# A change to a kernel

A Trainium2 kernel in raw Bass for eight cores. Each change is traced through the code before it is run; then its result is given, and at the end why.

## The inputs

From the reference program:

~~~python
kernel_name = 'mk_conv_seq_d1_conv_nchw256_fca91c'
_drawn_inputs = setup_inputs
def setup_inputs(seed: int = 0):
    np.random.seed(seed)
    _w = jnp.asarray
    def _rec_inputs():
        import jax
        import jax.numpy as jnp
        _gk = jax.random.key(seed)
        x = -0.0002091 + 1 * jax.random.normal(jax.random.fold_in(_gk, 1), (32, 256, 56, 56), jnp.float32)
        return x
    x = _rec_inputs()
    def _L0_conv_setup():
        import jax, jax.numpy as jnp
        import numpy as np
        N, C, H, W = (32, 256, 56, 56)
        COUT = 256
        E = 4
        D = 64
        EPS = 1e-05
        def _batchnorm(x, scale, bias):
            m = jnp.mean(x, axis=(0, 2, 3), keepdims=True)
            v = jnp.var(x, axis=(0, 2, 3), keepdims=True)
            xn = (x - m) * jax.lax.rsqrt(v + EPS)
            return xn * scale[None, :, None, None] + bias[None, :, None, None]
        key = jax.random.key(seed)
        ks = jax.random.split(key, 8)
        x = jax.random.normal(ks[0], (N, C, H, W), dtype=jnp.float32)
        dw_w = jax.random.normal(ks[1], (C, 1, 3, 3), dtype=jnp.float32) * 0.1
        bn1_scale = jnp.ones((C,), jnp.float32)
        bn1_bias = jnp.zeros((C,), jnp.float32)
        proj_w = jax.random.normal(ks[2], (D, C), dtype=jnp.float32) * 0.05
        proj_b = jnp.zeros((D,), jnp.float32)
        prototypes = jax.random.normal(ks[3], (E, D), dtype=jnp.float32) * 0.02
        gamma = jnp.array(1.0, jnp.float32)
        expert_w = jax.random.normal(ks[4], (E, COUT, C), dtype=jnp.float32) * 0.05
        bn2_scale = jnp.ones((COUT,), jnp.float32)
        bn2_bias = jnp.zeros((COUT,), jnp.float32)
        return {'x': x, 'dw_w': dw_w, 'bn1_scale': bn1_scale, 'bn1_bias': bn1_bias, 'proj_w': proj_w, 'proj_b': proj_b, 'prototypes': prototypes, 'gamma': gamma, 'expert_w': expert_w, 'bn2_scale': bn2_scale, 'bn2_bias': bn2_bias}
    _L0_conv_all = _L0_conv_setup()
    _L0_conv_in = {k: v for k, v in _L0_conv_all.items() if k in ('dw_w', 'bn1_scale', 'bn1_bias', 'proj_w', 'proj_b', 'prototypes', 'gamma', 'expert_w', 'bn2_scale', 'bn2_bias', )}
    del _L0_conv_all
    return {
        "x": x,
        "L0_conv_dw_w": _L0_conv_in["dw_w"],
        "L0_conv_bn1_scale": _L0_conv_in["bn1_scale"],
        "L0_conv_bn1_bias": _L0_conv_in["bn1_bias"],
        "L0_conv_proj_w": _L0_conv_in["proj_w"],
        "L0_conv_proj_b": _L0_conv_in["proj_b"],
        "L0_conv_prototypes": _L0_conv_in["prototypes"],
        "L0_conv_gamma": _L0_conv_in["gamma"],
        "L0_conv_expert_w": _L0_conv_in["expert_w"],
        "L0_conv_bn2_scale": _L0_conv_in["bn2_scale"],
        "L0_conv_bn2_bias": _L0_conv_in["bn2_bias"],
    }
def setup_inputs(seed=0):
    import zlib
    import numpy as np
    out = dict(_drawn_inputs(seed))
    spreads = {'L0_conv_bn1_scale': (1.0, 0.2),
     'L0_conv_bn1_bias': (0.0, 0.1),
     'L0_conv_proj_b': (0.0, 0.676),
     'L0_conv_bn2_scale': (1.0, 0.2),
     'L0_conv_bn2_bias': (0.0, 0.1)}
    factors = {}
    for name, (base, spread) in spreads.items():
        noise = np.random.default_rng([zlib.crc32(name.encode()), seed]).standard_normal(out[name].shape)
        drawn = base * np.exp(spread * noise) if base else spread * noise
        out[name] = jnp.asarray(drawn.astype(out[name].dtype))
    for name, factor in factors.items():
        out[name] = (out[name] * factor).astype(out[name].dtype)
    return out
~~~

## The kernel

This version passes the check below. Parts that the changes do not touch are left out, as marked.

~~~python
from contextlib import ExitStack
import numpy as np
import concourse.bass as bass
from concourse import mybir
fp32 = mybir.dt.float32
bf16 = mybir.dt.bfloat16
ALU = mybir.AluOpType
ACT = mybir.ActivationFunctionType
AX = mybir.AxisListType
N, C, H, W = 32, 256, 56, 56
E, D, COUT = 4, 64, 256
EPS = 1e-5
CORES = 8
OWN = COUT // CORES
P = 128
G = C // P
PIX = N * H * W
TAPS = 9
SIDE = 8
POS = SIDE * SIDE
HALO = 2
GRID = H // SIDE
GRID_ROW = GRID * N
COLS = GRID * GRID_ROW
DOWN = COLS - GRID_ROW
SUB = COLS // 4
# ... lines 27 to 69 stand in the diff
ALL_TILES = PIX // P
SENT_TILES = POS * SENT // P
TILES = 8
TILES_OF = [2, 6] + [TILES] * (SENT_TILES // TILES - 1)
SENT_UNITS = len(TILES_OF)
# ... lines 75 to 77 left out
CV_SLOTS = 3
EXPERT_COLS = E * OWN
COLUMNS = EXPERT_COLS + D + E
TILE_AT = BANK // 2
FLUSHES = 16
FLUSH_PAIRS = PAIRS // FLUSHES
BLOCK_ENDS = [33, 65, 84, 93, UNITS]
PIECES = 16
PIECE_TILES = ALL_TILES // PIECES
PIECE = PIECE_TILES * OWN
R_SLOTS, RING_SLOTS, LATE_SLOTS = 5, 4, 5
EARLY = R_SLOTS + LATE_SLOTS
# ... lines 90 to 92 left out
POOL_SCALES = PE_PIECES[5:]
OTHER_PIECES = [i for i in range(PIECES) if i not in PE_PIECES]
FIRST_HALF = PIECE_TILES // 2
OTHER_PARTS = [(0, 0, FIRST_HALF), (0, FIRST_HALF, PIECE_TILES)] + [(i, 0, PIECE_TILES) for i in OTHER_PIECES[1:]]
# ... lines 97 to 103 stand in the diff
MIXED = ALL_TILES * OWN
LATE_AT = PROD_SIZE + MIXED
KEPT_AT = TAPS_SIZE + X_SIZE + PLACE // 2
ARENA = max(KEPT_AT + KEPT_SIZE, LATE_AT + LATE_SLOTS * PIECE)
RING = STAGE_SLOTS * COLS
# ... lines 109 to 114 stand in the diff
    conv = nc.dram_tensor("conv_scratch", (PAIRS, G * POS, SENT), fp32, kind="Internal").ap()
    conv_kept_dram = nc.dram_tensor("conv_of_last_columns", (PAIRS, G * POS, KEPT), fp32, kind="Internal").ap()
    conv_pixels = conv.rearrange("p (g o) q -> p g (o q)", g=G)
    kept_pixels = conv_kept_dram.rearrange("p (g o) q -> p g (o q)", g=G)
    kept_by_position = conv_kept_dram.rearrange("p o q -> o p q")
    ctx = ExitStack()
    with ctx:
        def sb(name, shape, dt=fp32):
            return ctx.enter_context(nc.sbuf_tensor(name, shape, dt))
# ... lines 124 to 135 stand in the diff
        prod = arena[:, 0:SQ_AT].rearrange("p (t e o) -> p t e o", t=TILES, e=E)
        squares = arena[:, SQ_AT:PROD_SIZE].rearrange("p (t d) -> p t d", d=D)
        ring = sb("taps_then_conv_then_y_then_x_own", [P, RING])
        stage = ring[:, :].rearrange("p (s q) -> p s q", s=STAGE_SLOTS)
        y = ring[:, 0:CV_SLOTS * G * TILES * P].rearrange("p (s g q) -> p s g q", s=CV_SLOTS, g=G)
# ... lines 141 to 143 left out
        def kept_columns(first, count=1):
            where, at = (kept_first, first) if first < KEPT_FIRST else (kept_second, first - KEPT_FIRST)
            return where[:, at:at + count]
        def x_res(i):
            slot = i % X_PLACES
            where, at = (resid, slot) if slot < R_SLOTS else (ring, slot - EARLY)
            if R_SLOTS <= slot < EARLY:
                where, at = arena[:, LATE_AT:ARENA], slot - R_SLOTS
            return where[:, at * PIECE:(at + 1) * PIECE].rearrange("p (t o) -> p t o", o=OWN)
# ... lines 153 to 156 left out
        masks = sb("term_of_partition", [P, TERMS])
        tap_terms = sb("tap_terms", [P, C], bf16)
        weights = sb("experts_projection_linear", [P, G, COLUMNS])
# ... lines 160 to 172 left out
        constant = sb("constant_of_distance", [P, E])
# ... lines 174 to 177 left out
        spread = sb("var_about_channel_mean", [P, PAIRS])
        half_mean = sb("mean_of_half_everywhere", [P, P])
        half_col = sb("mean_of_half", [P, G])
        all_mean = sb("mean_of_all_everywhere", [P, P])
        bn1 = sb("bn1_params", [P, 2, G])
        bn2 = sb("bn2_params", [P, 2, OWN])
        mean1, aff1 = sb("mean1", [P, G]), sb("affine1", [P, 2, G])
        var1, root1, inv1, tmp1 = (sb(f"{n}1", [P, G]) for n in ("var_eps", "root", "inverse", "newton"))
# ... lines 186 to 198 left out
        psum = [ctx.enter_context(nc.psum_tensor(f"psum{i}", [P, 4 * BANK], fp32)) for i in range(2)]
        scaled_piece = psum[1][:, 0:PIECE].rearrange("p (t o) -> p t o", o=OWN)
        scale_again = psum[1][:, 4 * BANK - OWN:]
        def unit_psum(u):
            return psum[u % 2][:, 0:TILES_OF[u] * TILE_AT].rearrange("p (t c) -> p t c", c=TILE_AT)
        def part_with(p):
            block, i = p // BLOCK_PAIRS + 1, p % BLOCK_PAIRS
# ... lines 206 to 216 stand in the diff
        placed, placed_act, placed_dve = sem("placed"), sem("placed_kept_by_act"), sem("placed_kept_by_dve")
        patch_in = [sem(f"patch_loaded{i}") for i in range(X_SLOTS)]
# ... lines 219 to 226 stand in the diff
        var_ready, root_ready, norm_ready = sem("var_ready"), sem("root_ready"), sem("norm_ready")
        step_done = sem("vector_step_done")
        cv_in = [sem(f"conv_loaded{i}") for i in range(CV_SLOTS)]
        y_ready, unit_done, squared = sem("y_ready"), sem("unit_done"), sem("squared")
        summed_q, beyond_ready, exp_ready, gated = sem("q_summed"), sem("beyond_ready"), sem("exp_ready"), sem("gated")
        kept_copied, kept_out = sem("kept_copied"), sem("kept_stored")
        x_res_in = [sem(f"x_own_loaded{i}") for i in range(X_PLACES)]
        shifted, scaled, scaled_pool, summed = sem("x_shifted"), sem("mixture_scaled"), sem("mixture_scaled_by_pool"), sem("summed")
        split_done = sem("shift_split")
        out_ready, out_ready_pe = sem("out_ready"), sem("out_ready_of_pe_pieces")
        evacuated_half = sem("first_half_of_pe_piece_evacuated")
# ... lines 238 to 277 stand in the diff
                sp.dma_start(proto_d[:, :], protoT).then_inc(params_in, 16)
                sp.dma_start(proj_bias[:, :], projb.rearrange("(p a) -> p a", a=1)).then_inc(params_in, 16)
                sp.dma_start(gam[:, 0:1], gamma.partition_broadcast(P)).then_inc(params_in, 16)
                sp.dma_start(weights[:, :, 0:EXPERT_COLS], experts.rearrange("(g p) n -> p g n", g=G)).then_inc(params_in, 16)
                sp.dma_start(weights[:, :, EXPERT_COLS:EXPERT_COLS + D],
                             projT.rearrange("(g p) n -> p g n", g=G)).then_inc(params_in, 16)
                for i, v in enumerate((bn1s, bn1b)):
                    sp.dma_start(bn1[:, i, :], v.rearrange("(g p) -> p g", g=G)).then_inc(params_in, 16)
                for i, v in enumerate((bn2s, bn2b)):
                    sp.dma_start(bn2[:, i, :], v.partition_broadcast(P)).then_inc(params_in, 16)
            for p in range(PAIRS):
# ... lines 289 to 297 stand in the diff
            sp.wait_ge(kept_copied, PAIRS)
            def load_conv(u):
                pixels, first = (conv_pixels, 0) if u < SENT_UNITS else (kept_pixels, SENT_TILES)
                sp.dma_start(y[:, u % CV_SLOTS, :, 0:TILES_OF[u] * P],
                             pixels[:, :, (TILE_FROM[u] - first) * P:(TILE_FROM[u + 1] - first) * P]
                             ).then_inc(cv_in[u % CV_SLOTS], 16)
            def load_own(i):
                sp.dma_start(x_res(i), x_own[:, i * PIECE:(i + 1) * PIECE].rearrange("p (t o) -> p t o", o=OWN)
# ... lines 306 to 308 left out
            for u in range(UNITS - CV_SLOTS):
                sp.wait_ge(unit_done, u + 1)
                load_conv(u + CV_SLOTS)
                if u % 2 == 0 and u // 2 < FLUSHES:
                    first = u // 2 * FLUSH_PAIRS
                    sp.dma_start(kept_by_position[:, first:first + FLUSH_PAIRS], kept_columns(first, FLUSH_PAIRS)
                                 ).then_inc(kept_out, 16)
                if u == 2 * FLUSHES:
                    sp.wait_ge(kept_out, 16 * FLUSHES)
                if u in OWN_AT:
                    load_own(OWN_AT.index(u))
            sp.wait_ge(unit_done, UNITS)
            for i in range(EARLY, X_PLACES):
                load_own(i)
            for i in OUT_ORDER:
                if i in PE_PIECES:
                    sp.wait_ge(out_ready_pe, PE_PIECES.index(i) + 1)
                    sp.dma_start(out[:, i * PIECE:(i + 1) * PIECE], mixed[:, i * PIECE:(i + 1) * PIECE]
                                 ).then_inc(out_stored, 16)
                for n, (j, first, end) in enumerate(OTHER_PARTS):
                    if i == j:
                        part = slice(i * PIECE + first * OWN, i * PIECE + end * OWN)
                        sp.wait_ge(out_ready, n + 1)
                        sp.dma_start(out[:, part], mixed[:, part]).then_inc(out_stored, 16)
                if i + X_PLACES < PIECES:
                    load_own(i + X_PLACES)
            sp.wait_ge(out_stored, 16 * (len(PE_PIECES) + len(OTHER_PARTS)))
        @block.tensor
# ... lines 337 to 376 stand in the diff
            fold = psum[1][:, 3 * BANK:4 * BANK]
            for g in range(G):
                nc.tensor.matmul(fold[:, g * E:(g + 1) * E], proj_rows[:, g * P:(g + 1) * P], linear[:, :],
                                 start=True, stop=True)
            nc.tensor.matmul(fold[:, G * E:(G + 1) * E], ones[:, :], from_bias_sq[:, :],
                             start=True, stop=True).then_inc(folded, 1)
            pe.wait_ge(aggregated, PAIRS)
            nc.tensor.matmul(psum[0][:, 0:PAIRS], half_mean[:, :], mv1[:, :, 0], start=True, stop=True).then_inc(averages, 1)
            nc.tensor.matmul(psum[1][:, 0:G], mv1[:, :, 0], half_col[:, :], start=True, stop=True).then_inc(averages, 1)
            pe.wait_ge(centred, 1)
            nc.tensor.matmul(psum[1][:, BANK:BANK + G], spread[:, :], half_col[:, :], start=True, stop=True).then_inc(averages, 1)
            pe.wait_ge(fold_copied, 1)
            for u in range(UNITS):
                pe.wait_ge(y_ready, G * (u + 1))
                if u >= 2:
                    pe.wait_ge(gated, u - 1)
                for t in range(TILES_OF[u]):
                    for g in range(G):
                        done = nc.tensor.matmul(unit_psum(u)[:, t, 0:COLUMNS], y[:, u % CV_SLOTS, g, t * P:(t + 1) * P],
                                                weights[:, g, :], start=g == 0, stop=g == G - 1)
                done.then_inc(unit_done, 1)
            pe.wait_ge(aggregated, PAIRS + 1)
            nc.tensor.matmul(psum[1][:, BANK:BANK + OWN], all_mean[:, :], mv2[:, :, 0], start=True, stop=True).then_inc(averages, 1)
            pe.wait_ge(centred, 2)
            nc.tensor.matmul(psum[1][:, 0:OWN], all_mean[:, :], spread2[:, :], start=True, stop=True).then_inc(averages, 1)
            pe.wait_ge(ident_ready, 1)
            for k, i in enumerate(PE_PIECES):
                pe.wait_ge(x_res_in[i % X_PLACES], 16 * (i // X_PLACES + 1))
                first = 0
                for bank, n in enumerate(BANK_TILES):
# ... lines 407 to 410 left out
                    nc.tensor.matmul(psum[0][:, bank * BANK:bank * BANK + n * OWN], ident[:, :],
                                     x_res(i)[:, first:first + n].rearrange("p t o -> p (t o)"), start=True, stop=False)
                    first += n
                if i in POOL_SCALES:
                    pe.wait_ge(scaled_pool, POOL_SCALES.index(i) + 1)
# ... lines 416 to 418 left out
                first = 0
                for bank, n in enumerate(BANK_TILES):
                    there = psum[0][:, bank * BANK:bank * BANK + n * OWN]
                    at = i * PIECE_TILES + first
                    nc.tensor.matmul(there, ident[:, :], mixed[:, at * OWN:(at + n) * OWN], start=False, stop=False)
                    done = nc.tensor.matmul(there, term_ones[:, :], shift_terms[:, 0:n, :].rearrange("p t o -> p (t o)"),
                                            start=False, stop=True)
                    first += n
                    if bank % 2:
# ... lines 428 to 463 stand in the diff
                own = x_res(i)[:, first:end]
                nc.gpsimd.tensor_tensor(own, own, aff2[:, 1, :].unsqueeze(1).broadcast_to([P, end - first, OWN]),
                                        ALU.add).then_inc(shifted, 1)
            for part in OTHER_PARTS:
                shift(*part)
                k = OTHER_PIECES.index(part[0])
                if k in (5, 7):
                    piece = mixture[:, POOL_SCALES[(k - 5) // 2] * PIECE_TILES:(POOL_SCALES[(k - 5) // 2] + 1) * PIECE_TILES, :]
                    nc.gpsimd.tensor_tensor(piece, piece, aff2[:, 0, :].unsqueeze(1).broadcast_to([P, PIECE_TILES, OWN]),
# ... lines 473 to 494 stand in the diff
                    act.wait_ge(conv_measured, p - STAGE_SLOTS + 1)
                nc.scalar.activation(stage[:, p % STAGE_SLOTS].rearrange("p (j q) -> p j q", q=SUB),
                                     psum[p % 2][:, :].rearrange("p (j q) -> p j q", q=BANK)[:, :, 0:SUB],
# ... lines 498 to 505 stand in the diff
            def make_y(u):
                s = u % CV_SLOTS
                act.wait_ge(cv_in[s], 16 * (u // CV_SLOTS + 1))
                for g in range(G):
# ... lines 510 to 528 left out
            for term, part in enumerate((shift_high[:, 0], shift_high[:, 1], shift_rest[:, 1])):
                own = slice(term * TERM_AT, (term + 1) * TERM_AT)
                done = nc.scalar.activation(shift_terms[own], part[own].unsqueeze(1).broadcast_to([TERM_AT, BANK_TILES[0], OWN]),
                                            ACT.Copy)
            done.then_inc(shift_ready, 1)
            def relu(i):
                for n, (j, first, end) in enumerate(OTHER_PARTS):
                    if i == j:
                        act.wait_ge(summed, n + 1)
                        part = mixed[:, i * PIECE + first * OWN:i * PIECE + end * OWN]
                        nc.scalar.activation(part, part, ACT.Relu).then_inc(out_ready, 1)
            def relu_of_pe(i):
                k = PE_PIECES.index(i)
                split, rest = i * PIECE + BANK_TILES[0] * OWN, BANK_TILES[1] * OWN
                act.wait_ge(pe_summed, 2 * k + 1)
                nc.scalar.activation(mixed[:, i * PIECE:split], psum[0][:, 0:BANK_TILES[0] * OWN], ACT.Relu)
                nc.scalar.activation(mixed[:, split:split + rest], psum[0][:, BANK:BANK + rest], ACT.Relu).then_inc(evacuated_half, 1)
                act.wait_ge(pe_summed, 2 * k + 2)
                nc.scalar.activation(mixed[:, split + rest:(i + 1) * PIECE].rearrange("p (j q) -> p j q", q=rest),
                                     psum[0][:, 2 * BANK:].rearrange("p (j q) -> p j q", q=BANK)[:, :, 0:rest],
# ... lines 549 to 554 left out
        @block.vector
        def _(dve):
            steps = [0]
            def step(instruction):
                instruction.then_inc(step_done, 1)
# ... lines 560 to 567 stand in the diff
            step(nc.vector.tensor_tensor(tap_rest[:, 0], tap_rows, tap_high[:, 0], ALU.subtract))
            step(nc.vector.tensor_copy(tap_high[:, 1], tap_rest[:, 0]))
            nc.vector.tensor_tensor(tap_rest[:, 1], tap_rest[:, 0], tap_high[:, 1], ALU.subtract)
            step(nc.vector.tensor_scalar(tap_chosen[:, 0], tap_high[:, 0], masks[:, 0:1], None, ALU.mult))
            step(nc.vector.scalar_tensor_tensor(tap_chosen[:, 1], tap_high[:, 1], masks[:, 1:2], tap_chosen[:, 0], ALU.mult, ALU.add))
            nc.vector.scalar_tensor_tensor(tap_terms[:, :], tap_rest[:, 1], masks[:, 2:3], tap_chosen[:, 1], ALU.mult, ALU.add
                                           ).then_inc(terms_ready, 1)
# ... lines 575 to 585 stand in the diff
                dve.wait_ge(params_in, 16 * N_PARAMS)
                step(nc.vector.tensor_scalar(from_bias[:, :], proto_d[:, :], proj_bias[:, 0:1], None, ALU.subtract))
                nc.vector.tensor_scalar(linear[:, :], from_bias[:, :], -2.0, None, ALU.mult)
# ... lines 589 to 593 left out
                for h in range(2):
                    own = slice(h * POS, (h + 1) * POS)
                    nc.vector.memset(half_mean[own, own], 1.0 / POS)
                    nc.vector.memset(half_col[own, h:h + 1], 1.0 / POS)
                nc.vector.memset(all_mean[:, :], 1.0 / P)
                step(nc.vector.memset(term_ones[:, :], 0.0))
                for term in range(TERMS):
                    nc.vector.memset(term_ones[term * TERM_AT:term * TERM_AT + 1, :], 1.0)
            for p in range(PAIRS):
                if p + AHEAD < PAIRS:
                    copy_beside(p + AHEAD)
                dve.wait_ge(conv_kept, p + 1)
                for j in range(COLS // SUB):
                    done = nc.vector.bn_stats(st1[:, p % STAGE_SLOTS, 6 * j:6 * (j + 1)],
                                              stage[:, p % STAGE_SLOTS, j * SUB:(j + 1) * SUB])
                done.then_inc(conv_measured, 1)
# ... lines 610 to 630 left out
            nc.vector.tensor_copy(constant[:, :], fold[:, G * E:(G + 1) * E]).then_inc(fold_copied, 1)
            dve.wait_ge(aggregated, PAIRS)
# ... lines 633 to 640 left out
            def measure(count):
                done = None
                for b, k in to_measure[:count]:
                    first, end = blocks[b]
                    done = nc.vector.bn_stats(st2[:, k, b].rearrange("p h s -> p (h s)"),
# ... lines 646 to 676 left out
            for o in range(OWN):
                done = nc.vector.bn_aggr(mv2[:, o, :], st2[:, o // 2, :, o % 2, :])
            done.then_inc(aggregated, 1)
            dve.wait_ge(aggregated, PAIRS + 1)
            dve.wait_ge(averages, 4)
            about_mean(2, off2[:, :], off2_sq[:, :], spread2[:, :], mv2, psum[1][:, BANK:BANK + OWN])
            step(nc.vector.tensor_copy(mean2[:, :], psum[1][:, BANK:BANK + OWN]))
            dve.wait_ge(averages, 5)
            normalise(2, psum[1][:, 0:OWN], mean2[:, :], var2[:, :], root2[:, :], inv2[:, :], tmp2[:, :], aff2, bn2)
            dve.wait_ge(norm_ready, 2)
            step(nc.vector.tensor_copy(scale_again, aff2[:, 0, :]))
            rows = slice(0, TERMS * TERM_AT)
            step(nc.vector.tensor_copy(shift_high[:, 0], aff2[rows, 1, :]))
            step(nc.vector.tensor_tensor(shift_rest[:, 0], aff2[rows, 1, :], shift_high[:, 0], ALU.subtract))
            step(nc.vector.tensor_copy(shift_high[:, 1], shift_rest[:, 0]))
            nc.vector.tensor_tensor(shift_rest[:, 1], shift_rest[:, 0], shift_high[:, 1], ALU.subtract).then_inc(split_done, 1)
            def every_tile(count):
                return scale_again.unsqueeze(1).broadcast_to([P, count, OWN])
            for k, (i, first, end) in enumerate(OTHER_PARTS):
# ... lines 696 to 698 left out
                own = mixture[:, i * PIECE_TILES + first:i * PIECE_TILES + end, :]
                step(nc.vector.tensor_tensor(scaled_piece[:, first:end], own, every_tile(end - first), ALU.mult))
                dve.wait_ge(shifted, k + 1)
# ... lines 702 to 714 stand in the diff
    for term in range(TERMS):
        at[:, term * TAPS:(term + 1) * TAPS, term] = 1.0
    return at.reshape(P, TERMS)
def kernel(**inputs):
    import concourse.bacc as bacc
    from concourse.bass_utils import run_bass_kernel_spmd
    arr = {k.replace("L0_conv_", ""): np.asarray(v) for k, v in inputs.items()}
    x = arr["x"]
    padded = np.pad(x, ((0, 0), (0, 0), (1, 1), (1, 1))).reshape(N, G, P, H + 2, W + 2).transpose(2, 1, 3, 4, 0)
    ends = SIDE * (GRID - 1) + 1
    patches = np.stack([padded[:, :, r:r + ends:SIDE, c:c + ends:SIDE] for r, c in BASE], axis=1)
    last_row = np.stack([padded[:, :, H, c:c + ends:SIDE] for c in reversed(range(SIDE))], axis=1)
    last_col = np.stack([np.pad(padded, ((0, 0), (0, 0), (0, SIDE), (0, 0), (0, 0)))[:, :, r:r + ends:SIDE, W]
                         for r in LAST_COL_ROWS], axis=1)
    by_patch = x.reshape(N, C, GRID, SIDE, GRID, SIDE).transpose(1, 3, 5, 2, 4, 0).reshape(C, POS, COLS)
    by_patch = np.concatenate([by_patch[:, :, :SENT].reshape(C, -1), by_patch[:, :, SENT:].reshape(C, -1)],
                              axis=1).reshape(C, ALL_TILES, P)
    taps = np.zeros((ROW_GROUPS, 32, C), arr["dw_w"].dtype)
    for term in range(TERMS):
        taps[:, term * TAPS:(term + 1) * TAPS] = arr["dw_w"].reshape(G, P, TAPS).transpose(2, 1, 0).reshape(TAPS, C)
    shared = {
        "x": patches.reshape(PAIRS, POS, G, COLS), "x_last_row": last_row.reshape(PAIRS, SIDE, G, GRID_ROW),
        "x_last_col": last_col.reshape(PAIRS, len(LAST_COL_ROWS), G * GRID, N),
# ... lines 738 to 766 left out
~~~

## The check

Each version is built for the chip and then run in the instruction-level simulator with its race detector on. The run must end, and the outputs must be finite and agree with the reference within bounds. A version can fail by a data race, a semaphore race, a deadlock, NaN or inf, wrong values, a read of memory that it has not written, or a refusal by the build. The simulator fills memory that was never written with NaN and refuses most reads of bytes that still belong to an earlier tile.

## Change 1, to the kernel above

~~~diff
--- before.py
+++ after.py
@@ -27,43 +27,53 @@
 PAIRS = C // 2
 X_SLOTS, STAGE_SLOTS = 4, 4
 BANK = 512
-TOP = [(r, c) for c in reversed(range(SIDE)) for r in range(HALO)]
+CORNER = [(1, 1), (0, 1), (0, 0), (1, 0)]
 LEFT = [(r, c) for c in range(HALO) for r in range(HALO, SIDE)]
+TOP = [(r, c) for r in range(HALO) for c in reversed(range(HALO, SIDE))]
 INNER = [(r, c) for r in range(HALO, SIDE) for c in range(HALO, SIDE)]
 QUAD = P // 4
-BASE = TOP + LEFT + INNER
-SOURCE = BASE[:QUAD]
-BELOW_AT, BASE_AT, BESIDE_AT = 0, QUAD, 3 * QUAD
-CORNER_FROM, CORNER_AT, CORNER_STEP = len(TOP) - 4, QUAD // 2, 4
-UNUSED = (-1, -1)
-WINDOW = [(r + SIDE, c) for r, c in TOP] + [UNUSED] * (QUAD - CORNER_AT) + BASE + [(r, c + SIDE) for r, c in SOURCE]
-for _i, (_r, _c) in enumerate(TOP[CORNER_FROM:]):
-    WINDOW[CORNER_AT + _i * CORNER_STEP] = (_r + SIDE, _c + SIDE)
-LAST_ROW = slice(BELOW_AT, BELOW_AT + len(TOP), 2)
-LAST_COL = slice(SOURCE.index((0, 0)), SOURCE.index((SIDE - 1, 0)) + 1)
-BESIDE_LAST_COL = slice(BESIDE_AT + LAST_COL.start, BESIDE_AT + LAST_COL.stop)
-CORNER_LAST_ROW = slice(WINDOW.index((SIDE, SIDE + 1)), QUAD, 2 * CORNER_STEP)
-CORNER_LAST_COL = slice(WINDOW.index((SIDE, SIDE)), QUAD, CORNER_STEP)
-LAST_COL_ROWS = [r for r, c in SOURCE[LAST_COL]] + [r for r, c in WINDOW[CORNER_LAST_COL]]
-_USED = [w for w in WINDOW if w != UNUSED and max(w) < SIDE + HALO]
-assert len(WINDOW) == P and BELOW_AT + len(TOP) == CORNER_AT and len(BASE) == POS
+BASE = CORNER + LEFT + TOP + INNER
+BELOW = [(r + SIDE, c) for r, c in BASE[:QUAD]]
+BESIDE = [(r, c + SIDE) for r, c in BASE[:QUAD // G]]
+AROUND = BELOW + BESIDE + [(r + SIDE, c) for r, c in BESIDE]
+BELOW_ROWS, BESIDE_AT, CORNER_AT = 2 * QUAD, 2 * QUAD, 3 * QUAD
+def rows_of(first, count):
+    return slice(G * first, G * (first + count))
+ACROSS = SIDE - HALO
+LAST_ROWS = [(slice(0, ACROSS), rows_of(AROUND.index((SIDE, SIDE - 1)), ACROSS)),
+             (slice(ACROSS, SIDE), rows_of(AROUND.index((SIDE, 1)), HALO))]
+CORNER_LAST_ROW = rows_of(AROUND.index((SIDE, SIDE + 1)), HALO)
+BESIDE_LAST_COL = rows_of(AROUND.index((0, SIDE)), SIDE)
+LAST_CORNER = rows_of(AROUND.index((SIDE, SIDE)), 1)
+LAST_COL_ROWS = list(range(SIDE)) + [SIDE]
+_USED = BASE + [w for w in AROUND if max(w) < SIDE + HALO]
+assert len(BASE) == len(AROUND) == POS and len(CORNER + LEFT) == QUAD // G
 assert set(_USED) == {(r, c) for r in range(SIDE + HALO) for c in range(SIDE + HALO)} and len(_USED) == len(set(_USED))
-assert WINDOW[LAST_ROW] == [(SIDE, c) for c in reversed(range(SIDE))] and all(c == 0 for r, c in SOURCE[LAST_COL])
-assert WINDOW[CORNER_LAST_ROW] == [(SIDE, SIDE + 1), (SIDE, SIDE)] and all(c == SIDE for r, c in WINDOW[CORNER_LAST_COL])
+assert [w for _, rows in LAST_ROWS for w in AROUND[rows.start // G:rows.stop // G]] == [(SIDE, c) for c in reversed(range(SIDE))]
+assert AROUND[CORNER_LAST_ROW.start // G:CORNER_LAST_ROW.stop // G] == [(SIDE, SIDE + 1), (SIDE, SIDE)]
+assert AROUND[BESIDE_LAST_COL.start // G:BESIDE_LAST_COL.stop // G] == [(r, SIDE) for r in range(SIDE)]
 TERMS = 3
 ROW_GROUPS = 4
 GROUP_ROWS = TERMS * TAPS
-PLACE = POS // ROW_GROUPS * P
-BLOCK_PAIRS = 8
-BLOCK_CH = 2 * BLOCK_PAIRS
+BLOCK_PAIRS = 4
+BLOCK_CH = G * BLOCK_PAIRS
 BLOCKS = PAIRS // BLOCK_PAIRS
-AT_ONCE = 16
-PARTS = POS // AT_ONCE
-OF_GROUP = AT_ONCE // ROW_GROUPS
-PART_COLS = OF_GROUP * BLOCK_CH
+PARTS = G
+PART_COPIES = 3
+PART_PAIRS = [1, 2]
 AHEAD = 2
-PART_PAIRS = [i for i in range(BLOCK_PAIRS) if i % 3][:PARTS]
 PREPARE_AT = 4
+OF_PATCH = POS // ROW_GROUPS
+OF_BOTTOM = HALO * SIDE // ROW_GROUPS
+OF_RIGHT = SIDE - HALO
+PLACED_AT = [0, OF_PATCH, OF_PATCH + OF_BOTTOM]
+PLACED = OF_PATCH + OF_BOTTOM + OF_RIGHT
+def placed_by(group):
+    bottom = POS - HALO * SIDE + OF_BOTTOM * group
+    return ([(o, BASE) for o in range(OF_PATCH * group, OF_PATCH * (group + 1))]
+            + [(o, AROUND) for o in range(bottom, bottom + OF_BOTTOM)]
+            + [(SIDE * r + SIDE - HALO + group, AROUND) for r in range(OF_RIGHT) if group < HALO])
+PLACE = PLACED * P + 2
 KEPT = 192
 KEPT_FIRST = 88
 SENT = COLS - KEPT
@@ -97,7 +107,7 @@
 OUT_ORDER = [0, 1, 2, 3, 4, 5, 6, 7, 8, 10, 9, 12, 11, 13, 14, 15]
 BANK_TILES = [13, 12, 12, 12]
 TERM_AT = 32
-TAPS_SIZE = 2 * BLOCK_CH * POS
+TAPS_SIZE = 2 * BLOCK_PAIRS * 2 * G * POS
 X_SIZE = X_SLOTS * 2 * COLS
 KEPT_SIZE = KEPT_FIRST * KEPT
 PROD_SIZE = TILES * (EXPERT_COLS + D)
@@ -109,6 +119,8 @@
 RESID_KEPT = (PAIRS - KEPT_FIRST) * KEPT
 assert CV_SLOTS * G * TILES * P <= RING and RING_SLOTS * PIECE <= RING and RESID_KEPT + STAGE_SLOTS * 24 <= R_SLOTS * PIECE
 assert sum(BANK_TILES) == PIECE_TILES and max(BANK_TILES) * OWN <= BANK and PAIRS % FLUSHES == KEPT_FIRST % FLUSH_PAIRS == 0
+EDGE_SIZE = X_SLOTS * GRID * N
+assert KEPT_AT + KEPT_SIZE + EDGE_SIZE <= ARENA and PLACED * BLOCK_PAIRS <= BANK - SUB
 assert TILE_FROM[-1] == ALL_TILES and SENT_TILES * P == POS * SENT
 def build(nc, x, x_last_row, x_last_col, taps, term_masks, taps_place, bn1s, bn1b, proj, projT, projb, protoT, gamma,
           experts, bn2s, bn2b, x_own, out):
@@ -124,12 +136,14 @@
         def sem(name):
             return ctx.enter_context(nc.semaphore(name))
         arena = sb("taps_x_kept_then_mixture", [P, ARENA])
-        taps_at = arena[:, 0:TAPS_SIZE].rearrange("p (b c o) -> p b c o", b=2, o=POS)
+        taps_at = arena[:, 0:TAPS_SIZE].rearrange("p (b i a h o) -> p b i a h o", b=2, i=BLOCK_PAIRS, a=2, h=G)
         x_all = arena[:, TAPS_SIZE:TAPS_SIZE + X_SIZE]
-        x_ring = x_all.rearrange("p (s h q) -> p s h q", s=X_SLOTS, h=2)
+        x_ring = x_all.rearrange("p (s a q) -> p s a q", s=X_SLOTS, a=2)
         x_rows = x_all.rearrange("p (s y q) -> p s y q", s=X_SLOTS, q=GRID_ROW)
-        place = arena[:, TAPS_SIZE + X_SIZE:KEPT_AT].bitcast(bf16).rearrange("p (i k) -> p i k", k=P)
+        place = arena[:, TAPS_SIZE + X_SIZE:KEPT_AT].bitcast(bf16)
         kept_first = arena[:, KEPT_AT:KEPT_AT + KEPT_SIZE].rearrange("p (c q) -> p c q", q=KEPT)
+        edge = (arena[:, KEPT_AT + KEPT_SIZE:KEPT_AT + KEPT_SIZE + EDGE_SIZE]
+                .rearrange("p (s y n) -> p s y n", s=X_SLOTS, n=N))
         mixed = arena[:, PROD_SIZE:LATE_AT]
         mixture = mixed.rearrange("p (t o) -> p t o", o=OWN)
         SQ_AT = TILES * EXPERT_COLS
@@ -206,11 +220,17 @@
             return (block, PART_PAIRS.index(i)) if block < BLOCKS and i in PART_PAIRS else None
         def parts_by(p):
             return sum(part_with(q) is not None for q in range(p + 1))
-        def part_places(block, part):
-            return taps_at[:, block % 2, :, AT_ONCE * part:AT_ONCE * (part + 1)].rearrange("p c (g i) -> p c g i", g=ROW_GROUPS)
-        def part_psum(half, at):
-            return (psum[half].rearrange("p (g q) -> p g q", q=BANK)[:, :, at:at + PART_COLS]
-                    .rearrange("p g (i c) -> p c g i", i=OF_GROUP))
+        def copy_part(copy, block, part, half, placed_by_it):
+            to = taps_at[:, block % 2]
+            there = psum[half].rearrange("p (g q) -> p g q", q=BANK)[:, :, SUB:SUB + PLACED * BLOCK_PAIRS]
+            there = there.rearrange("p g (n i) -> p i g n", i=BLOCK_PAIRS)
+            bottom = POS - HALO * SIDE
+            copy(to[:, :, 0, part].rearrange("p i (g n) -> p i g n", g=ROW_GROUPS),
+                 there[:, :, :, 0:OF_PATCH]).then_inc(placed_by_it, 1)
+            copy(to[:, :, 1, part, bottom:].rearrange("p i (g n) -> p i g n", g=ROW_GROUPS),
+                 there[:, :, :, PLACED_AT[1]:PLACED_AT[2]]).then_inc(placed_by_it, 1)
+            copy(to[:, :, 1, part, 0:bottom].rearrange("p i (r c) -> p i c r", c=SIDE)[:, :, SIDE - HALO:],
+                 there[:, :, 0:HALO, PLACED_AT[2]:]).then_inc(placed_by_it, 1)
         place_in, taps_in, params_in = sem("place_loaded"), sem("taps_loaded"), sem("params_loaded")
         terms_ready = sem("tap_terms_ready")
         fold_ready, folded, fold_copied = sem("fold_ready"), sem("folded"), sem("fold_copied")
@@ -219,8 +239,9 @@
         halo_in = [sem(f"halo_loaded{i}") for i in range(X_SLOTS)]
         corner_in = [sem(f"corner_loaded{i}") for i in range(X_SLOTS)]
         cleared, cleared_pool, below_copied = sem("outside_cleared"), sem("outside_cleared_by_pool"), sem("below_copied")
-        below_copied_pool = sem("below_copied_by_pool")
-        beside_copied = sem("beside_copied")
+        beside_copied, corner_copied = sem("beside_copied"), sem("corner_copied")
+        edge_in = [sem(f"last_column_loaded{i}") for i in range(X_SLOTS)]
+        taps_cleared = sem("taps_outside_cleared")
         conv_done, conv_kept, conv_measured = sem("conv_done"), sem("conv_kept"), sem("conv_measured")
         conv_out = [sem(f"conv_stored{i}") for i in range(STAGE_SLOTS)]
         aggregated, averages, centred = sem("aggregated"), sem("averages"), sem("centred")
@@ -238,40 +259,36 @@
         ident_cleared, ident_ready, pe_summed, shift_ready = sem("identity_cleared"), sem("identity_ready"), sem("summed_by_pe"), sem("shift_terms_ready")
         out_stored = sem("out_stored")
         N_PARAMS = 10
-        HALO_LOADS, CORNER_LOADS = 16 * 4, 16 * 2
+        HALO_LOADS, CLEARS = 16 * 3, 3
         def wait_cleared(engine, p):
             if p < X_SLOTS // 2:
                 engine.wait_ge(cleared, p + 1)
             elif p < X_SLOTS:
-                engine.wait_ge(cleared_pool, p + 1 - X_SLOTS // 2)
-        def load_corner(queue, p):
+                engine.wait_ge(cleared_pool, CLEARS * (p + 1 - X_SLOTS // 2))
+        def load_last_corner(queue, p):
             s = p % X_SLOTS
-            for h in range(2):
-                queue.dma_start(x_rows[CORNER_AT:QUAD:CORNER_STEP, s, h * GRID:(h + 1) * GRID - 1, 0:GRID_ROW - N],
-                             x[p, CORNER_FROM:len(TOP), h].rearrange("o (y q) -> o y q", q=GRID_ROW)[:, 1:, N:]
-                             ).then_inc(corner_in[s], 16)
-        def load_corner_ends(queue, p):
-            s, across = p % X_SLOTS, len(TOP) // 2
-            queue.dma_start(x_ring[CORNER_LAST_ROW, s, :, DOWN:COLS - N], x_last_row[p, across - 2:across, :, N:]).then_inc(halo_in[s], 16)
-            queue.dma_start(x_rows[CORNER_LAST_COL, s, :, GRID_ROW - N:], x_last_col[p, SIDE:]).then_inc(halo_in[s], 16)
+            queue.dma_start(x_ring[LAST_CORNER, s, 1, COLS - N:],
+                            x_last_col[p, SIDE].rearrange("(h y) n -> h y n", h=G)[:, GRID - 1]).then_inc(corner_in[s], 16)
         def load_last(queue, p):
             s = p % X_SLOTS
-            queue.dma_start(x_ring[LAST_ROW, s, :, DOWN:], x_last_row[p]).then_inc(halo_in[s], 16)
-            queue.dma_start(x_rows[BESIDE_LAST_COL, s, :, GRID_ROW - N:], x_last_col[p, 0:SIDE]).then_inc(halo_in[s], 16)
+            for given, rows in LAST_ROWS:
+                queue.dma_start(x_ring[rows, s, 1, DOWN:], x_last_row[p, given].rearrange("c h q -> (c h) q")).then_inc(halo_in[s], 16)
+            queue.dma_start(edge[BESIDE_LAST_COL, s].rearrange("p y n -> p (y n)"),
+                            x_last_col[p, 0:SIDE].rearrange("r (h y) n -> (r h) (y n)", h=G)).then_inc(edge_in[s], 16)
+            queue.dma_start(x_ring[CORNER_LAST_ROW, s, 1, DOWN:COLS - N],
+                            x_last_row[p, ACROSS:, :, N:].rearrange("c h q -> (c h) q")).then_inc(halo_in[s], 16)
         block = ctx.enter_context(nc.Block())
         @block.sync
         def _(sp):
             def load_patch(p):
-                sp.dma_start(x_ring[BASE_AT:BESIDE_AT, p % X_SLOTS], x[p]).then_inc(patch_in[p % X_SLOTS], 16)
+                sp.dma_start(x_ring[:, p % X_SLOTS, 0], x[p].rearrange("o h q -> (o h) q")).then_inc(patch_in[p % X_SLOTS], 16)
             sp.dma_start(tap_rows, taps).then_inc(taps_in, 16)
             sp.dma_start(masks[:, :], term_masks).then_inc(taps_in, 16)
-            load_patch(0)
             sp.dma_start(place, taps_place).then_inc(place_in, 16)
-            for p in range(1, X_SLOTS):
+            for p in range(X_SLOTS):
                 load_patch(p)
-            for p in range(X_SLOTS):
+            for p in range(AHEAD, X_SLOTS):
                 wait_cleared(sp, p)
-                load_corner_ends(sp, p)
                 load_last(sp, p)
             with nc.allow_non_contiguous_dma(reason="small parameters, once"):
                 sp.dma_start(proj_rows[:, :], proj).then_inc(params_in, 16)
@@ -289,9 +306,10 @@
                 if p + X_SLOTS < PAIRS:
                     sp.wait_ge(conv_done, p + 1)
                     load_patch(p + X_SLOTS)
-                    load_last(sp, p + X_SLOTS)
                 sp.wait_ge(conv_kept, p + 1)
                 sp.dma_start(conv[p], stage[:, p % STAGE_SLOTS, 0:SENT]).then_inc(conv_out[p % STAGE_SLOTS], 16)
+                if p + X_SLOTS < PAIRS:
+                    load_last(sp, p + X_SLOTS)
             for stored in conv_out:
                 sp.wait_ge(stored, 16 * (PAIRS // STAGE_SLOTS))
             sp.wait_ge(conv_measured, PAIRS)
@@ -337,40 +355,43 @@
         def _(pe):
             pe.wait_ge(place_in, 16)
             pe.wait_ge(terms_ready, 1)
-            def place_part(block, part, half, at):
-                for i in range(AT_ONCE):
-                    i, group = divmod(i, ROW_GROUPS)
-                    rows, to = slice(32 * group, 32 * group + GROUP_ROWS), group * BANK + at + i * BLOCK_CH
-                    done = nc.tensor.matmul(psum[half][:, to:to + BLOCK_CH], place[rows, OF_GROUP * part + i, :],
-                                            tap_terms[rows, block * BLOCK_CH:(block + 1) * BLOCK_CH], start=True, stop=True)
+            def place_part(block, part, half):
+                for n in range(PLACED):
+                    for group in range(ROW_GROUPS):
+                        if n < len(placed_by(group)):
+                            rows, to = slice(32 * group, 32 * group + GROUP_ROWS), group * BANK + SUB + n * BLOCK_PAIRS
+                            at = 2 + n * P - part
+                            done = nc.tensor.matmul(psum[half][:, to:to + BLOCK_PAIRS],
+                                                    place[rows, at:at + P],
+                                                    tap_terms[rows, block * BLOCK_CH + part:(block + 1) * BLOCK_CH:G],
+                                                    start=True, stop=True)
                 return done
             for part in range(PARTS):
-                half, i = divmod(part, PARTS // 2)
-                done = place_part(0, part, half, i * PART_COLS)
-                if i == PARTS // 2 - 1:
-                    done.then_inc(placed, 1)
-            pe.wait_ge(placed_act, PARTS // 2)
-            pe.wait_ge(placed_dve, PARTS // 2)
+                place_part(0, part, part).then_inc(placed, 1)
+            pe.wait_ge(placed_act, PART_COPIES)
+            pe.wait_ge(placed_dve, PART_COPIES)
             for p in range(PAIRS):
                 s, block = p % X_SLOTS, p // BLOCK_PAIRS
                 if p >= 2:
                     pe.wait_ge(conv_kept, p - 1)
                     if part_with(p - 2):
-                        pe.wait_ge(placed_act, PARTS // 2 + parts_by(p - 2))
+                        pe.wait_ge(placed_act, PART_COPIES * (1 + parts_by(p - 2)))
                 if p % BLOCK_PAIRS == 0:
-                    pe.wait_ge(placed_act, PARTS // 2 + parts_by(p - 1))
-                pe.wait_ge(below_copied, p + 1)
-                pe.wait_ge(below_copied_pool, p + 1)
-                pe.wait_ge(beside_copied, p + 1)
-                pe.wait_ge(halo_in[s], HALO_LOADS * (p // X_SLOTS + 1))
-                pe.wait_ge(corner_in[s], CORNER_LOADS * (p // X_SLOTS + 1))
-                for j in range(COLS // SUB):
-                    for h in range(2):
-                        done = nc.tensor.matmul(psum[p % 2][h * POS:(h + 1) * POS, j * BANK:j * BANK + SUB],
-                                                taps_at[:, block % 2, 2 * (p % BLOCK_PAIRS) + h, :],
-                                                x_ring[:, s, h, j * SUB:(j + 1) * SUB], start=True, stop=True)
+                    pe.wait_ge(placed_act, PART_COPIES * (1 + parts_by(p - 1)))
+                pe.wait_ge(patch_in[s], 16 * (p // X_SLOTS + 1))
+                for a in range(2):
+                    if a == 1:
+                        pe.wait_ge(below_copied, p + 1)
+                        pe.wait_ge(beside_copied, 2 * (p + 1))
+                        pe.wait_ge(corner_copied, p + 1)
+                        pe.wait_ge(halo_in[s], HALO_LOADS * (p // X_SLOTS + 1))
+                        pe.wait_ge(corner_in[s], 16 * (p // X_SLOTS + 1))
+                    for j in range(COLS // SUB):
+                        done = nc.tensor.matmul(psum[p % 2][:, j * BANK:j * BANK + SUB],
+                                                taps_at[:, block % 2, p % BLOCK_PAIRS, a].rearrange("p h o -> p (h o)"),
+                                                x_ring[:, s, a, j * SUB:(j + 1) * SUB], start=a == 0, stop=a == 1)
                 if part_with(p):
-                    done = place_part(*part_with(p), p % 2, SUB)
+                    done = place_part(*part_with(p), p % 2)
                 done.then_inc(conv_done, 1)
             pe.wait_ge(conv_kept, PAIRS)
             pe.wait_ge(fold_ready, 1)
@@ -428,36 +449,41 @@
                         done.then_inc(pe_summed, 1)
         @block.gpsimd
         def _(pool):
+            nc.gpsimd.memset(taps_at[:, :, :, 1].rearrange("p b i h o -> p (b i) (h o)"), 0.0).then_inc(taps_cleared, 1)
+            pool.wait_ge(taps_cleared, 1)
             for i in range(X_SLOTS // 2, X_SLOTS):
-                nc.gpsimd.memset(x_ring[0:QUAD, i], 0.0)
-                nc.gpsimd.memset(x_rows[BESIDE_AT:P, i, :, GRID_ROW - N:], 0.0).then_inc(cleared_pool, 1)
-                pool.wait_ge(cleared_pool, i + 1 - X_SLOTS // 2)
+                done = CLEARS * (i - X_SLOTS // 2)
+                nc.gpsimd.memset(edge[BESIDE_AT:CORNER_AT, i], 0.0).then_inc(cleared_pool, 1)
+                pool.wait_ge(cleared_pool, done + 1)
+                nc.gpsimd.memset(x_ring[0:BELOW_ROWS, i, 1, DOWN:], 0.0).then_inc(cleared_pool, 1)
+                pool.wait_ge(cleared_pool, done + 2)
+                nc.gpsimd.memset(x_ring[CORNER_AT:P, i, 1, DOWN:], 0.0).then_inc(cleared_pool, 1)
+                pool.wait_ge(cleared_pool, done + CLEARS)
             nc.gpsimd.memset(ident[:, :], 0.0).then_inc(ident_cleared, 1)
             pool.wait_ge(ident_cleared, 1)
             nc.gpsimd.affine_select(out=ident[:, :], in_=ident[:, :], compare_op=ALU.not_equal, fill=1.0, base=0,
                                     pattern=[[-1, P]], channel_multiplier=1).then_inc(ident_ready, 1)
-            def copy_below(p):
+            def copy_corner(p):
                 if p >= AHEAD + 1:
                     pool.wait_ge(kept_copied, p - AHEAD)
-                wait_cleared(pool, p)
-                pool.wait_ge(patch_in[p % X_SLOTS], 16 * (p // X_SLOTS + 1))
-                nc.gpsimd.tensor_copy(x_ring[BELOW_AT:BELOW_AT + len(TOP), p % X_SLOTS, 1, 0:DOWN],
-                                      x_ring[BASE_AT:BASE_AT + len(TOP), p % X_SLOTS, 1, GRID_ROW:]).then_inc(below_copied_pool, 1)
+                pool.wait_ge(beside_copied, 2 * (p + 1))
+                nc.gpsimd.tensor_copy(x_ring[CORNER_AT:P, p % X_SLOTS, 1, 0:DOWN],
+                                      x_ring[BESIDE_AT:CORNER_AT, p % X_SLOTS, 1, GRID_ROW:]).then_inc(corner_copied, 1)
             for p in range(X_SLOTS):
                 wait_cleared(pool, p)
-                load_corner(pool, p)
+                load_last_corner(pool, p)
             pool.wait_ge(ident_ready, 1)
             for p in range(AHEAD):
-                copy_below(p)
-                pool.wait_ge(below_copied_pool, p + 1)
+                copy_corner(p)
+                pool.wait_ge(corner_copied, p + 1)
             for p in range(PAIRS):
                 if p + AHEAD < PAIRS:
-                    copy_below(p + AHEAD)
-                    pool.wait_ge(below_copied_pool, p + AHEAD + 1)
+                    copy_corner(p + AHEAD)
+                    pool.wait_ge(corner_copied, p + AHEAD + 1)
                 pool.wait_ge(conv_kept, p + 1)
                 nc.gpsimd.tensor_copy(kept_columns(p)[:, 0], stage[:, p % STAGE_SLOTS, SENT:COLS]).then_inc(kept_copied, 1)
                 if p + X_SLOTS < PAIRS:
-                    load_corner(pool, p + X_SLOTS)
+                    load_last_corner(pool, p + X_SLOTS)
             pool.wait_ge(split_done, 1)
             def shift(i, first, end):
                 pool.wait_ge(x_res_in[i % X_PLACES], 16 * (i // X_PLACES + 1))
@@ -473,22 +499,25 @@
                                             ALU.mult).then_inc(scaled_pool, 1)
         @block.scalar
         def _(act):
+            for p in range(AHEAD):
+                wait_cleared(act, p)
+                load_last(act, p)
             def copy_below(p):
-                wait_cleared(act, p)
                 act.wait_ge(patch_in[p % X_SLOTS], 16 * (p // X_SLOTS + 1))
-                nc.scalar.activation(x_ring[BELOW_AT:BELOW_AT + len(TOP), p % X_SLOTS, 0, 0:DOWN],
-                                     x_ring[BASE_AT:BASE_AT + len(TOP), p % X_SLOTS, 0, GRID_ROW:], ACT.Copy
-                                     ).then_inc(below_copied, 1)
+                nc.scalar.activation(x_ring[0:BELOW_ROWS, p % X_SLOTS, 1, 0:DOWN],
+                                     x_ring[0:BELOW_ROWS, p % X_SLOTS, 0, GRID_ROW:], ACT.Copy).then_inc(below_copied, 1)
+            def by_act(to, given):
+                return nc.scalar.activation(to, given, ACT.Copy)
+            act.wait_ge(taps_cleared, 1)
             for p in range(AHEAD):
                 copy_below(p)
                 if p == 0:
                     act.wait_ge(placed, 1)
-                    for part in range(PARTS // 2):
-                        nc.scalar.activation(part_places(0, part), part_psum(0, part * PART_COLS), ACT.Copy).then_inc(placed_act, 1)
+                    copy_part(by_act, 0, 0, 0, placed_act)
             for p in range(PAIRS):
                 act.wait_ge(conv_done, p + 1)
                 if part_with(p):
-                    nc.scalar.activation(part_places(*part_with(p)), part_psum(p % 2, SUB), ACT.Copy).then_inc(placed_act, 1)
+                    copy_part(by_act, *part_with(p), p % 2, placed_act)
                 if p >= STAGE_SLOTS:
                     act.wait_ge(conv_out[p % STAGE_SLOTS], 16 * (p // STAGE_SLOTS))
                     act.wait_ge(kept_copied, p - STAGE_SLOTS + 1)
@@ -498,8 +527,6 @@
                                      ACT.Copy).then_inc(conv_kept, 1)
                 if p + AHEAD < PAIRS:
                     copy_below(p + AHEAD)
-                if p + X_SLOTS < PAIRS:
-                    load_corner_ends(act, p + X_SLOTS)
             nc.scalar.activation(root_of_one[:, :], ones[:, 0:1], ACT.Sqrt)
             act.wait_ge(var_ready, 1)
             nc.scalar.activation(root1[:, :], var1[:, :], ACT.Sqrt).then_inc(root_ready, 1)
@@ -560,8 +587,9 @@
                 steps[0] += 1
                 dve.wait_ge(step_done, steps[0])
             for i in range(X_SLOTS // 2):
-                nc.vector.memset(x_ring[0:QUAD, i], 0.0)
-                nc.vector.memset(x_rows[BESIDE_AT:P, i, :, GRID_ROW - N:], 0.0).then_inc(cleared, 1)
+                nc.vector.memset(edge[BESIDE_AT:CORNER_AT, i], 0.0)
+                nc.vector.memset(x_ring[0:BELOW_ROWS, i, 1, DOWN:], 0.0)
+                nc.vector.memset(x_ring[CORNER_AT:P, i, 1, DOWN:], 0.0).then_inc(cleared, 1)
             nc.vector.memset(ones[:, :], 1.0)
             dve.wait_ge(taps_in, 32)
             step(nc.vector.tensor_copy(tap_high[:, 0], tap_rows))
@@ -575,11 +603,14 @@
             def copy_beside(p):
                 s = p % X_SLOTS
                 dve.wait_ge(patch_in[s], 16 * (p // X_SLOTS + 1))
-                nc.vector.tensor_copy(x_rows[BESIDE_AT:P, s, :, 0:GRID_ROW - N],
-                                      x_rows[BASE_AT:BASE_AT + QUAD, s, :, N:]).then_inc(beside_copied, 1)
+                nc.vector.tensor_copy(x_rows[BESIDE_AT:CORNER_AT, s, GRID:, 0:GRID_ROW - N],
+                                      x_rows[0:QUAD, s, 0:GRID, N:]).then_inc(beside_copied, 1)
+                dve.wait_ge(edge_in[s], 16 * (p // X_SLOTS + 1))
+                nc.vector.tensor_copy(x_rows[BESIDE_AT:CORNER_AT, s, GRID:, GRID_ROW - N:],
+                                      edge[BESIDE_AT:CORNER_AT, s]).then_inc(beside_copied, 1)
             dve.wait_ge(placed, 2)
-            for part in range(PARTS // 2):
-                nc.vector.tensor_copy(part_places(0, PARTS // 2 + part), part_psum(1, part * PART_COLS)).then_inc(placed_dve, 1)
+            dve.wait_ge(taps_cleared, 1)
+            copy_part(nc.vector.tensor_copy, 0, 1, 1, placed_dve)
             for p in range(AHEAD):
                 copy_beside(p)
             def prepare():
@@ -702,13 +733,14 @@
                 nc.vector.tensor_tensor(own, scaled_piece[:, first:end], x_res(i)[:, first:end], ALU.add).then_inc(summed, 1)
                 dve.wait_ge(summed, k + 1)
 def places():
-    at = np.zeros((P, POS // ROW_GROUPS, P), np.float32)
-    for o in range(POS):
-        part, group, i = o // AT_ONCE, o % AT_ONCE // OF_GROUP, o % OF_GROUP
-        for t in range(TAPS):
-            k = WINDOW.index((o // SIDE + t // 3, o % SIDE + t % 3))
-            for term in range(TERMS):
-                at[32 * group + term * TAPS + t, OF_GROUP * part + i, k] = 1.0
+    at = np.zeros((P, PLACE), np.float32)
+    for group in range(ROW_GROUPS):
+        for n, (o, window) in enumerate(placed_by(group)):
+            for t in range(TAPS):
+                w = (o // SIDE + t // 3, o % SIDE + t % 3)
+                if w in window:
+                    for term in range(TERMS):
+                        at[32 * group + term * TAPS + t, 2 + n * P + G * window.index(w)] = 1.0
     return at.astype(mybir.dt.np(bf16))
 def term_masks():
     at = np.zeros((ROW_GROUPS, 32, TERMS), np.float32)
~~~

### Trace

1. Hunks, in order.
 - Constants: new `BASE` order, `AROUND` (64 positions), block of 4 pairs, `PLACED`, `PLACE`.
 - `TAPS_SIZE` is rewritten; `EDGE_SIZE` and an assert are added.
 - `taps_at` gains axes a and h; `x_ring` is (slot, a, q); `edge` is new in the arena.
 - `copy_part` makes three copies per part out of PSUM.
 - Semaphores `corner_copied`, `edge_in`, `taps_cleared` come in; `below_copied_pool` goes.
 - Loaders: `load_last_corner`, `load_last`. SP moves `load_last` after the store.
 - PE: `place_part`, and conv as two accumulated K=128 matmuls per bank.
 - Pool: clears and `copy_corner`. ACT: first `load_last`, `copy_below`. DVE: clears, `copy_beside`.
 - `places()` is two-dimensional.

2. Geometry. `BASE` is CORNER 4, LEFT 12, TOP 12, INNER 36: 64. `AROUND` is 32 below, 16 beside, 16 corner. Used: 64 + 16 + 16 + 4 = 100 = 10×10, so the set assert holds. `AROUND.index((8,7))` is 16, rows 32:44, c = 7..2; `(8,1)` is 1, rows 2:6. `(0,8)` is 34, rows 68:84. `(8,9)` is 49, rows 98:102. The order asserts hold.

3. Space. COLS = 1568, SUB = 392, DOWN = 1344. PLACED = 16+4+6 = 26, PLACE = 3330 bf16 = 1665 words. KEPT_AT = 2048+12544+1665 = 16257; + 16896 = 33153; + 896 = 34049. ARENA is at least 26624+7840 = 34464, so the assert holds and the arena does not grow. PSUM: 26×4 = 104 ≤ 120.

4. Does moving `kept_first` hurt later reuse? It now ends at 33153, and the fifth late slot begins at 32896, which it did not reach before. `load_own` into that slot is issued at `OWN_AT`, which is left out. The other late slots already lay over `kept_first`, and SP waits `kept_out` for 16×16 at u = 32. The printed lines show no early load, so no fault can be rested on this.

5. Is the shifted `place` slice right? Ones stand at column 2+nP+2k, always even. Part 0 starts at 2+nP, giving row 2k; part 1 starts at 1+nP, giving row 2k+1. Could the previous n's last one leak in? It stands at 2+(n-1)P+126 = nP, below 1+nP. An odd bf16 start is a multiple of 2 bytes, and the Trainium skill's SBUF page requires only element alignment. The moving slice `block*8+part : (block+1)*8 : 2` has four columns, matching channels stored as 2p+g. The output is therefore block diagonal over h.

6. PSUM for placing. Group g writes only bank g, columns 392 + 4n, so row tiles never share a bank. Groups 2 and 3 stop at n = 19; the third copy reads `there[:, :, 0:HALO, PLACED_AT[2]:]`, groups 0 and 1 only. Nothing unwritten is read. The semaphore is on the last matmul (n = 25, group 1), and the TensorE page states that matmuls finish in program order.

7. `copy_part` shapes: [P,4,4,16], [P,4,4,4], [P,4,2,6] on both sides. The third maps group 0/1 to c = 6/7 and n to r = 0..5, matching `SIDE * r + SIDE - HALO + group`. Every other around entry must be zero: the Pool memset covers both buffers with a = 1, `taps_cleared` is waited by ACT and DVE before their copies, and PE follows `placed_act` and `placed_dve` at 3 each.

8. Does the conv accumulation survive `start=True`? Bank j gets a = 0 with start, then a = 1 without; the four banks are separate and placing starts only after both passes. A start by `place_part` clears bits in banks whose groups are complete, and data stay. The next conv there starts afresh.

9. Tap buffering. p = 1 and 2 place block 1 into psum[1] and psum[0]. PE at p = 3 waits `placed_act` 3×(1+1) = 6; at p = 4 it waits 9, both through `part_with(p-2)` and through the block test. ACT reaches 3, 6, 9. Buffer block%2 was last read two blocks before, finished by `conv_done`. The last block, p = 124..127, has block 32, not < 32, so there is no placing.

10. Is every byte of x a = 1 written before PE reads it? Rows 0:64: `copy_below` gives 0:1344, clear plus halo the rest. Rows 64:96: columns 0:192 of each y from x shifted, 192:224 from `edge`. Rows 96:128: `copy_corner` 0:1344, clear plus loads the rest. Unloaded edge rows are zeroed. Values agree: (8,9) at y = 6 takes c = 1 at x+1; (8,8) at the end takes `x_last_col` r = 8, y = 6, padded (56,56).

11. Clears. `cleared` reaches 2, one per DVE slot; `CLEARS` = 3 per Pool slot, so p = 2 waits 3 and p = 3 waits 6. ACT, SP and Pool all call `wait_cleared` before writing cleared rows. `edge` loads come after them, and DVE reads only after `edge_in`.

12. Counts. `load_last` posts three on `halo_in`, 48 = `HALO_LOADS`; one on `edge_in`; Pool posts 16 on `corner_in`. `beside_copied` goes up by 2 per pair and PE and Pool wait 2(p+1). Could two pairs' increments mix on a slot? Pair p+4's loads follow `conv_done` p+1 or `conv_kept` p+1, and PE had waited the earlier totals before that, the one of `edge_in` through `beside_copied`.

13. Reuse of slot s by p+4. `load_patch` follows `conv_done` p+1; PE had by then waited `below_copied`, both beside copies and `corner_copied`, so all readers of a = 0, `edge` and the beside rows are done. The engine copies for p+4 wait its `patch_in` (Pool's through `beside_copied`), closing their write after PE's read.

14. Deadlock at start: DVE clears, then taps, `placed` 2; PE needs only place and terms. ACT loads pairs 0 and 1 after `cleared`, so `edge_in` arrives; Pool then gets `beside_copied`. Pairs 2 and 3 come from SP once Pool has cleared, before Pool waits on DVE. Middle trip p = 60: DVE needs `edge_in` of 62, issued by SP in trip 58 after `conv_kept` 59, already past. Pool's copy 62 waits `kept_copied` 60, from its own trip 59. It closes, and the last trips skip by `p + AHEAD < PAIRS`.

15. Legality: engine operands start at partitions 0, 64 or 96; Pool touches only SBUF; the new DMA shapes match, (12,224), (4,224), (16,224), (4,192), (2,32).

16. No fault was found. The riskiest access is `copy_corner` reading beside rows that DVE fills in two pieces; `pool.wait_ge(beside_copied, 2 * (p + 1))` closes it. Left-out lines (`OWN_AT`, tensor declarations) hold the remaining doubt. The forecast is a pass.

Verdict before the run: it passes the check (chance of passing: 86 in 100).

### Result

The version passed the check. It also gave the right result on a Trainium2 chip.

## Why change 1 passed

A near version failed with a data race:

~~~text
RaceCondition: Serialization hazard (Pool instruction with Q7 core 4 writing SBUF partitions 64-79 then Pool instruction with Q7 core 0 writing SBUF partitions 64-79): the earlier instruction is Pool instruction #5 and engine Pool is only synchronized with Pool instructions through #4 when the current instruction issues; two Q7 cores both reading, or both writing, the same 16 SBUF partitions at the same time can corrupt data and hang the Pool engine (seen on trn2 hardware). Make the Pool engine wait for the earlier instruction's completion before it issues the current one.
Earlier instruction:
[cut]
~~~

From that version to this one:

~~~diff
--- before.py
+++ after.py
@@ -260,10 +260,10 @@
         out_stored = sem("out_stored")
         N_PARAMS = 10
-        HALO_LOADS = 16 * 3
+        HALO_LOADS, CLEARS = 16 * 3, 3
         def wait_cleared(engine, p):
             if p < X_SLOTS // 2:
                 engine.wait_ge(cleared, p + 1)
             elif p < X_SLOTS:
-                engine.wait_ge(cleared_pool, p + 1 - X_SLOTS // 2)
+                engine.wait_ge(cleared_pool, CLEARS * (p + 1 - X_SLOTS // 2))
         def load_last_corner(queue, p):
             s = p % X_SLOTS
@@ -451,9 +451,13 @@
         def _(pool):
             nc.gpsimd.memset(taps_at[:, :, :, 1].rearrange("p b i h o -> p (b i) (h o)"), 0.0).then_inc(taps_cleared, 1)
+            pool.wait_ge(taps_cleared, 1)
             for i in range(X_SLOTS // 2, X_SLOTS):
-                nc.gpsimd.memset(edge[BESIDE_AT:CORNER_AT, i], 0.0)
-                nc.gpsimd.memset(x_ring[0:BELOW_ROWS, i, 1, DOWN:], 0.0)
+                done = CLEARS * (i - X_SLOTS // 2)
+                nc.gpsimd.memset(edge[BESIDE_AT:CORNER_AT, i], 0.0).then_inc(cleared_pool, 1)
+                pool.wait_ge(cleared_pool, done + 1)
+                nc.gpsimd.memset(x_ring[0:BELOW_ROWS, i, 1, DOWN:], 0.0).then_inc(cleared_pool, 1)
+                pool.wait_ge(cleared_pool, done + 2)
                 nc.gpsimd.memset(x_ring[CORNER_AT:P, i, 1, DOWN:], 0.0).then_inc(cleared_pool, 1)
-                pool.wait_ge(cleared_pool, i + 1 - X_SLOTS // 2)
+                pool.wait_ge(cleared_pool, done + CLEARS)
             nc.gpsimd.memset(ident[:, :], 0.0).then_inc(ident_cleared, 1)
             pool.wait_ge(ident_cleared, 1)
~~~

The easiest place to break is the run of Pool memsets in partly different partition ranges. The memset of `taps_at[:, :, :, 1]` covers all 128 partitions from start 0, so core 4 writes partitions 64-79. The next, `edge[BESIDE_AT:CORNER_AT, i]`, starts at partition 64, so core 0 writes 64-79. They touch different bytes, but two cores are writing the same 16 partitions. The Trainium skill's GPSIMD page states that consecutive Pool instructions are no barrier between cores.

The near version had no `pool.wait_ge(taps_cleared, 1)` between them. Its message, core 4 then core 0 on partitions 64-79 with instruction #5 unsynchronized, fits this pair alone: in the printed Pool code only the `edge` memsets write from start partition 64, and before them only the taps memset has core 4 on 64-79, so #5 is the taps memset. This version adds that wait.

The three clears of one slot cover 64-95, 0-63 and 96-127, which are disjoint, so their mutual waits are not what this message shows to be needed. The wait after the last of them, for `done + CLEARS`, does put each clear's completion before the full-width `ident` memset, where core 4 writes 64-79 again. `CLEARS` scales `wait_cleared` to the three increments per slot: slot 2 waits 3, slot 3 waits 6. No run of a version with only the first wait added is shown.

The trace in hindsight. The forecast was right, but the trace never reached the place where the near version broke. Steps 7, 11 and 14 take the Pool clears only as data written before use, counts and absence of a cycle; no step asks which Q7 cores write which partitions. Step 16 names `copy_corner` as riskiest, whereas the run points at the first two Pool memsets.

Step 15 is false in "engine operands start at partitions 0, 64 or 96": `rows = slice(32 * group, ...)` also makes `place[rows, at:at + P]` start at 32.

Step 4 rested on left-out lines (`OWN_AT`); the pass settles that doubt and the tensor-declaration doubt of step 16 for this run. The correct chip result is reported separately.

To carry over. When a Pool memset over part of the partitions is put after a full-width one, count the Q7 cores from each operand's start partition and check for a completion wait wherever two different cores get the same 16 partitions, even if the bytes differ.
